# A change to a kernel

A Trainium2 kernel in raw Bass. Each change is traced through the code before it is run; then its result is given, and at the end why.

## The inputs

From the reference program:

~~~python
kernel_name = 'mk_xattn_ffn_d2_seqx_r4_0f458c'
~~~

The reference program's inputs, by name, type and shape:

~~~text
x: float32 [16, 512, 256]
ctx_1024: float32 [16, 1601, 256]
mask_BxS2_if1: int32 [16, 1601]
L0_xattn_q_w: float32 [256, 256]
L0_xattn_q_b: float32 [256]
L0_xattn_k_w: float32 [256, 256]
L0_xattn_k_b: float32 [256]
L0_xattn_v_w: float32 [256, 256]
L0_xattn_v_b: float32 [256]
L0_xattn_o_w: float32 [256, 256]
L0_xattn_o_b: float32 [256]
L0_ffn_wf: float32 [256, 256]
L0_ffn_uf: float32 [256, 256]
L0_ffn_bf: float32 [256]
L0_ffn_wi: float32 [256, 256]
L0_ffn_ui: float32 [256, 256]
L0_ffn_bi: float32 [256]
L0_ffn_wc: float32 [256, 256]
L0_ffn_uc: float32 [256, 256]
L0_ffn_bc: float32 [256]
L0_ffn_wo: float32 [256, 256]
L0_ffn_uo: float32 [256, 256]
L0_ffn_bo: float32 [256]
L0_ffn_in_c: float32 [256]
L1_xattn_W_q: float32 [256, 256]
L1_xattn_b_q: float32 [256]
L1_xattn_W_k: float32 [256, 256]
L1_xattn_b_k: float32 [256]
L1_xattn_W_v: float32 [256, 256]
L1_xattn_b_v: float32 [256]
L1_xattn_W_o: float32 [256, 256]
L1_xattn_b_o: float32 [256]
L1_ffn_Wg: float32 [8, 256]
L1_ffn_W1: float32 [8, 256, 1024]
L1_ffn_b1: float32 [8, 1024]
L1_ffn_W2: float32 [8, 1024, 256]
L1_ffn_b2: float32 [8, 256]
~~~

## The kernel

This version passes the check below. Parts that the changes do not touch are left out, as marked.

~~~python
from contextlib import ExitStack
import numpy as np
import concourse.bass as bass
from concourse import mybir
ACT = mybir.ActivationFunctionType
ALU = mybir.AluOpType
AX = mybir.AxisListType.X
F32 = mybir.dt.float32
F32R = mybir.dt.float32r
BF16 = mybir.dt.bfloat16
I32 = mybir.dt.int32
U32 = mybir.dt.uint32
P = 128
BATCH, SQ, SK, D = 16, 512, 1601, 256
HEADS, HD = 16, 16
GROUP = 4
NG = HEADS // GROUP
STEPS = BATCH * NG
WINDOW = 64
KC = D // P
QT = SQ // P
TOKENS = BATCH * SQ
TILES = TOKENS // P
# ... lines 24 to 27 left out
EXPERTS, TOPK, HID = 8, 2, 1024
# ... lines 29 to 41 left out
class Space:
# ... lines 43 to 45 left out
    def sb(self, name, shape, dt=F32):
        return self.ctx.enter_context(self.nc.sbuf_tensor(f"{self.stage}_{name}", shape, dt))
    def ps(self, name, shape, dt=F32):
# ... lines 49 to 53 left out
    def sems(self, name, n):
        return [self.sem(f"{name}{i}") for i in range(n)]
class Ring:
# ... lines 57 to 63 left out
    def full(self, name, n):
        return n * self.per_pass + self.names.index(name) + 1
    def before(self, name, n):
        k = self.names.index(name)
        same = [i for i in range(self.per_pass) if i % self.banks == k % self.banks]
        earlier = [i for i in same if i < k]
# ... lines 70 to 77 left out
def at_least(eng, sem, value):
    if not (isinstance(value, int) and value <= 0):
        eng.wait_ge(sem, value)
# ... lines 81 to 114 left out
def chain_link(eng, sem, base):
    count = [0]
    def link(ins):
        count[0] += 1
        ins.then_inc(sem, 1)
# ... lines 120 to 143 stand in the diff
        ones = s.sb("ones", [P, 64])
# ... lines 145 to 150 stand in the diff
        rest = [s.sb(f"rest{u}", [P, SQ]) for u in range(UNITS)]
        parts = [[s.sb(f"parts{i}{u}", [P, PART, SQ], BF16) for u in range(UNITS)] for i in range(2)]
        v0 = [s.sb(f"v0{i}", [P, QT, D]) for i in range(2)]
        xn = [s.sb(f"xn{i}", [P, QT, D]) for i in range(2)]
        xnT = [s.sb(f"xnT{i}", [P, KC, SQ]) for i in range(2)]
# ... lines 156 to 158 left out
        const_in, mask_in = s.sem("const_in"), s.sem("mask_in")
        ctx_in, x_rd = s.sems("ctx_in", BUFS), s.sems("x_in", BUFS)
        full, read = s.sem("full"), s.sem("read")
        t_full, t_read = s.sem("t_full"), s.sem("t_read")
        zero_set, half_set, ones_set, ones_out = (
            s.sem("zero_set"), s.sem("half_set"), s.sem("ones_set"), s.sem("ones_out"))
        xbuf_zeroed, dump_in, dump_set = s.sems("xbuf_zeroed", 2), s.sem("dump_in"), s.sem("dump_set")
# ... lines 166 to 187 stand in the diff
                sp.dma_start(t[:, :], d[k]).then_inc(const_in, 16)
            for h in range(2):
                sp.dma_start(bv0[:, h, :], d["bv0"].partition_broadcast(P)).then_inc(const_in, 16)
            sp.dma_start(cos[:, :], d["cos"]).then_inc(const_in, 16)
            sp.dma_start(sin[:, :], d["sin"]).then_inc(const_in, 16)
# ... lines 193 to 197 left out
            def store_parts(n, u):
                sp.wait_ge(low_done[u], n + 1)
                rows = d["k0" if u < 2 else "q0"].rearrange("(b g) r (h k) -> b g (r h) k", g=NG, h=GROUP)[n]
# ... lines 201 to 204 left out
            for n in range(BATCH):
                if n > 0:
                    store_parts(n - 1, 2)
# ... lines 208 to 214 stand in the diff
                if n == 0:
                    sp.wait_ge(rows_done, 2)
                    sp.dma_start(d["bias1"], bias[:, :]).then_inc(rows_out, 16)
# ... lines 218 to 220 left out
            for i in range(2):
                for u in range(UNITS):
# ... lines 223 to 226 left out
        def _(pool):
# ... lines 228 to 232 left out
            def power(n):
                pool.wait_ge(var_done, n + 1)
                nc.gpsimd.tensor_tensor(rstd[:, :], var_eps[:, :], minus_half[:, :], ALU.pow).then_inc(rstd_done, 1)
            def zero_rows(k):
                t, rows = zero[k % 2], slice(k * ZROWS, (k + 1) * ZROWS)
                at_least(pool, xbuf_zeroed[k % 2], 16 * (k // 2))
# ... lines 239 to 249 stand in the diff
                                        ALU.subtract).then_inc(low_done[u], 1)
            power(0)
            pool.wait_ge(ones_set, 1)
# ... lines 253 to 267 stand in the diff
                    pool.wait_ge(zero_set, 2)
# ... lines 269 to 276 stand in the diff
                pool.wait_ge(xbuf_zeroed[i], 16 * ((ZEROS + 1 - i) // 2))
# ... lines 278 to 283 stand in the diff
                    act.wait_ge(parts_out[n % 2][u], 32 * (n // 2))
                nc.scalar.copy(parts[n % 2][u][:, 0, :], whole[u][:, :]).then_inc(high_done[u], 1)
            def mid(n, u):
                act.wait_ge(rest_done[u], n + 1)
                nc.scalar.copy(parts[n % 2][u][:, 1, :], rest[u][:, :]).then_inc(mid_done[u], 1)
            def read_turned(n):
# ... lines 290 to 311 stand in the diff
        def _(dve):
            def measure(n):
                dve.wait_ge(x_rd[n % BUFS], 16 * (n // BUFS + 1))
                for i in range(QT):
                    ins = nc.vector.bn_stats(stats[:, i, :], x_in[n % BUFS][:, i, :])
                ins.then_inc(stats_done, 1)
                dve.wait_ge(stats_done, n + 1)
                for i in range(QT):
                    ins = nc.vector.bn_aggr(mv[:, i, :], stats[:, i, :])
                ins.then_inc(mean_done, 1)
                dve.wait_ge(mean_done, n + 1)
                nc.vector.tensor_scalar(var_eps[:, :], mv[:, :, 1], EPS, None, ALU.add).then_inc(var_done, 1)
            def centre(n):
# ... lines 325 to 327 left out
                for i in range(QT):
                    ins = nc.vector.tensor_scalar(xn[n % 2][:, i, :], x_in[n % BUFS][:, i, :], mv[:, i, 0:1],
                                                  rstd[:, i:i + 1], ALU.subtract, ALU.mult)
                ins.then_inc(xn_done, 1)
            def rest_of(n, u):
                dve.wait_ge(high_done[u], n + 1)
                if n > 0:
# ... lines 335 to 356 stand in the diff
                                            ALU.add).then_inc(read, 1)
            for n in range(2):
                measure(n)
# ... lines 360 to 390 stand in the diff
                for c in range(KC):
                    at_least(pe, t_read, KC * (n - 1) + c + 1)
# ... lines 393 to 427 stand in the diff
        self.n = i * 4 + k
        self.slot, self.par = k % 4, k % 2
        self.turn = i + k // 4
# ... lines 431 to 440 left out
class Eighth:
    def __init__(self, i, k):
        self.i, self.k = i, k
        self.n = i * 8 + k
        self.slot, self.par, self.group = k % 8, k % 2, k % GROUP
        self.turn, self.batch = i + k // 8, i * 2 + k // GROUP
# ... lines 447 to 451 left out
def window_attention(nc, d):
# ... lines 453 to 455 left out
    HQ = GROUP * QT
# ... lines 457 to 459 left out
    UNITS = GROUP
# ... lines 461 to 485 left out
    with ExitStack() as ctx:
        sp_ = Space(nc, ctx, "win")
        sb, ps = sp_.sb, sp_.ps
# ... lines 489 to 505 left out
        sem, sems = sp_.sem, sp_.sems
        const_in, ones_in, pads_set, zeros_set = sem("const_in"), sem("ones_in"), sem("pads_set"), sem("zeros_set")
        stack_in, shift_in = sems("stack_in", STACKS), sems("shift_in", STACKS)
# ... lines 509 to 514 left out
        attn_out = sems("attn_out", 2)
# ... lines 516 to 520 left out
        def _(sp):
# ... lines 522 to 525 left out
            def load(s):
# ... lines 527 to 529 left out
                for parts in (3, 2, 1):
                    rows = parts * HD
                    sp.dma_start(k[at:at + rows, :, :], src[0:rows].rearrange("r (h k) -> r h k", h=GROUP)).then_inc(into, 16)
                    at += rows
                at = 0
                for part, times in ((0, 3), (1, 2), (2, 1)):
                    for _ in range(times):
                        sp.dma_start(q[at:at + HD, :, :].rearrange("r h k -> r (h k)"),
                                     srq[part * HD:(part + 1) * HD]).then_inc(into, 16)
# ... lines 539 to 546 left out
            def window(s, first, left):
                if not first:
                    sp.wait_ge(score_full, UNITS * s.n)
                    sp.sem_inc(carry, 1)
# ... lines 551 to 562 left out
        def _(pool):
            for i in range(2):
                nc.gpsimd.memset(vaug[i][:, :, :, :], 0.0).then_inc(pads_set, 1)
                pool.wait_ge(pads_set, 2 * i + 1)
                nc.gpsimd.memset(vaug[i][:, :, :, HD:HD + 1], 1.0).then_inc(pads_set, 1)
            pool.wait_ge(pads_set, 4)
            def place_values(s):
                pool.wait_ge(value_in, 16 * (s.batch + 1))
                pool.sem_inc(place_start, 1)
# ... lines 572 to 581 left out
        def _(act):
# ... lines 583 to 596 left out
            def window(s, first, left):
                for h in range(GROUP):
                    act.wait_ge(score_full, UNITS * s.n + h + 1)
# ... lines 600 to 609 left out
        def _(dve):
# ... lines 611 to 613 left out
            def item(kind, s, j, number, bank):
                dve.wait_ge(item_full, number + 1)
                if kind == "turn":
                    if not (isinstance(s.n, int) and s.n < 2):
                        b = s.plus(-2)
                        dve.wait_ge(shift_in[b.slot], 16 * (b.turn + 1))
                    nc.vector.tensor_copy(shiftT[s.par][:, :], item_bank[bank][:, :].bitcast(BF16)[:, 0:P]).then_inc(item_read, 1)
# ... lines 621 to 646 left out
        def _(pe):
            pe.wait_ge(const_in, 32)
            def item(kind, s, j, number, bank):
                at_least(pe, item_read, number - 2)
                ps = item_bank[bank]
# ... lines 652 to 656 left out
                if j == 0:
                    pe.wait_ge(stack_in[s.slot], 16 * STACK_DMAS * (s.turn + 1))
# ... lines 659 to 666 left out
            def scores(s, h):
                at_least(pe, exp_done, UNITS * s.n + h - 1)
                ps = score[h % 2]
# ... lines 670 to 678 left out
            def values(s, kt):
                if kt == 0:
                    pe.wait_ge(vaug_done, s.n + 1)
                    at_least(pe, value_read, s.n)
                    pe.wait_ge(exp_done, UNITS * s.n + UNITS)
                for h in range(GROUP):
                    a, z = kt * P, min(kt * P + SPAN, SQ)
                    src = prob[h][s.par][:, kt // 2, kt % 2 * SPAN:kt % 2 * SPAN + z - a]
                    ins = nc.tensor.matmul(value[32 * h:32 * h + 32, a:z], vaug[s.par][:, kt, h, :], src,
                                           start=(kt == 0), stop=True, skip_group_check=True)
                if kt == kts - 1:
                    ins.then_inc(value_done, 1)
            for it in prologue:
                item(*it)
            def window(s, first, left):
                items = window_items(s, left)
                pe.wait_ge(shift_in[s.slot], 16 * (s.turn + 1))
# ... lines 696 to 707 left out
def full_attention(nc, d):
# ... lines 709 to 715 left out
    SCORE_BANKS = 4
# ... lines 717 to 721 left out
    CHUNKS = [(a, min(a + 512, SK)) for a in range(0, SK - 512, 512)] + [(SK - K_LAST - 1, SK)]
    LAST = len(CHUNKS) - 1
    VTILES = [[0, 1], [2, 3], [4, 5], [6, 7], [8, 9], [10], [11], [12]]
    KEY_JOBS = [[("K", c, j) for j in range(4)] for c in range(KC)]
    VALUE_JOBS = [("V", tiles, None) for tiles in VTILES]
    JOBS = [KEY_JOBS[0], VALUE_JOBS[0:4], KEY_JOBS[1], VALUE_JOBS[4:8]]
# ... lines 728 to 732 left out
    EXPS = KT * GROUP
    UNITS = EXPS + 4
# ... lines 735 to 760 left out
        for other in other_halves():
# ... lines 762 to 792 left out
    with ExitStack() as ctx:
        sp_ = Space(nc, ctx, "full")
        sb, ps = sp_.sb, sp_.ps
# ... lines 796 to 802 left out
        high = [sb(f"high{c}", [P, SK], F32R) for c in range(KC)]
# ... lines 804 to 813 left out
        ident = sb("ident", [P, P])
        sem, sems = sp_.sem, sp_.sems
        const_in, ones_in, ones_set, zeros_set = sem("const_in"), sem("ones_in"), sem("ones_set"), sem("zeros_set")
        ctx_in, keep_in, carry = sem("ctx_in"), sem("keep_in"), sem("carry")
        kept_done, high_start, high_done, low_done = sem("kept_done"), sem("high_start"), sem("high_done"), sem("low_done")
        stack_in, shift_in = sems("stack_in", 4), sems("shift_in", 4)
# ... lines 820 to 823 left out
        attn_out = sems("attn_out", 2)
        value_weights_in = sem("value_weights_in")
        CONSTS = 3
# ... lines 827 to 833 left out
        def _(sp):
# ... lines 835 to 839 left out
            sp.dma_start(bk[:, :], d["bk1"]).then_inc(const_in, 16)
            sp.dma_start(ident[:, :], d["ident"]).then_inc(const_in, 16)
# ... lines 842 to 851 left out
            sp.sem_inc(carry, 1)
            load_context(1, 1)
            sp.wait_ge(ones_in, 256)
            def load(s):
                k, q, into = kst[s.slot], qst[s.slot], stack_in[s.slot]
                c = s.slot // 2
                for half_row in range(2):
# ... lines 859 to 863 left out
                    sp.dma_start(k[m + BIAS_ROW:m + BIAS_ROW + 1, :, :],
                                 d["bias1"][s.turn].unsqueeze(0).unsqueeze(0).broadcast_to([1, 2, SK])).then_inc(into, 16)
# ... lines 866 to 931 left out
        def _(act):
            act.wait_ge(const_in, 16 * CONSTS)
            act.wait_ge(ones_set, 2)
            def read_job(number, at, what, b, vpar):
                kind, a, j = what
                act.wait_ge(score_full, number + 1)
                bank = score[number % SCORE_BANKS if isinstance(number, int) else at]
                if kind == "K":
# ... lines 940 to 943 left out
                    nc.scalar.activation(low[a][:, lo:hi], bank[:, 0:hi - lo], ACT.Identity,
                                         bias=bk[:, a:a + 1]).then_inc(score_read, 1)
# ... lines 946 to 1005 left out
        def _(pe):
# ... lines 1007 to 1010 left out
            def job(number, at, what, b, cpar):
                kind, a, j = what
                at_least(pe, score_read, number - SCORE_BANKS + 1)
                bank = score[number % SCORE_BANKS if isinstance(number, int) else at]
                if kind == "K":
                    if a == 0 and j == 0:
                        pe.wait_ge(ctx_in, 16 * (b + 1))
                    lo, hi = KEY_CHUNKS[j]
                    for kc in range(KC):
                        ins = nc.tensor.matmul(bank[:, 0:hi - lo], wk[:, kc, a * P:(a + 1) * P], ctxT[cpar][:, kc, lo:hi],
                                               start=(kc == 0), stop=(kc == KC - 1))
                    ins.then_inc(score_full, 1)
                else:
                    rows = min(P, SK - a[0] * P)
                    for i, t in enumerate(a):
                        for kc in range(KC):
                            ins = nc.tensor.matmul(bank[0:rows, i * D:(i + 1) * D], ctxT[cpar][:, kc, t * P:t * P + rows],
                                                   wv[:, kc, :], start=(kc == 0), stop=(kc == KC - 1))
                    ins.then_inc(score_full, 1)
            def item(kind, s, j, number, bank):
                at_least(pe, item_read, number - 2)
                ps = item_bank[bank]
# ... lines 1033 to 1054 left out
            def values(s, kt):
                rows = min(P, SK - kt * P)
                if kt == 0:
                    at_least(pe, value_read, s.n)
                pe.wait_ge(score_read, unit(s, "exp", GROUP * kt + GROUP - 1) + 1)
                for h in range(GROUP):
                    ins = nc.tensor.matmul(value[32 * h:32 * h + VW, :], vaug[batch_par(s)][0:rows, kt, GROUP * s.slot + h, :],
                                           prob_of(s, h, kt)[0:rows, :], start=(kt == 0), stop=(kt == KT - 1))
                ins.then_inc(value_done, 1)
# ... lines 1064 to 1096 left out
        ins = nc.vector.bn_stats(stats[:, i, :], x[:, i, :])
# ... lines 1098 to 1101 left out
        ins = nc.vector.bn_aggr(mv[:, i, :], stats[:, i, :])
# ... lines 1103 to 1107 left out
        ins = nc.vector.tensor_scalar(xn[:, i, :], x[:, i, :], mv[:, i, 0:1], rstd[:, i:i + 1],
                                      ALU.subtract, ALU.mult)
# ... lines 1110 to 1114 left out
def close_window(nc, d):
    GATES = [(g, m) for m in range(KC) for g in "fic"]
    NGATE = len(GATES)
    EARLY = 4
    BUFS = 3
    dattn = d["attn0"].rearrange("(b g) (h r) q -> b (g h) r q", g=NG, h=GROUP)
    with ExitStack() as ctx:
# ... lines 1122 to 1136 left out
        ident = s.sb("ident", [P, P])
# ... lines 1138 to 1143 left out
        c0 = s.sb("c0", [P, KC])
# ... lines 1145 to 1160 left out
        const_in, half_set, rec_in, raw_in = s.sem("const_in"), s.sem("half_set"), s.sem("rec_in"), s.sem("raw_in")
# ... lines 1162 to 1174 left out
        CONSTS, RECS = 8, 7
# ... lines 1176 to 1292 left out
        def _(dve):
# ... lines 1294 to 1304 left out
            def add(n):
                dve.wait_ge(res_ready, n + 1)
                if n >= BUFS:
                    dve.wait_ge(x_out[n % BUFS], 16 * (n // BUFS))
                for j in range(2):
                    dve.wait_ge(o_full, 2 * n + j + 1)
                    nc.vector.tensor_tensor(x[n % BUFS][:, 2 * j:2 * j + 2, :],
                                            obank[j][:, :].rearrange("p (i f) -> p i f", i=2),
                                            res[n % BUFS][:, 2 * j:2 * j + 2, :], ALU.add).then_inc(o_read, 1)
            def measure(n):
                dve.wait_ge(o_read, 2 * n + 2)
                for i in range(QT):
                    ins = nc.vector.bn_stats(stats[:, i, :], x[n % BUFS][:, i, :])
                ins.then_inc(stats_done, 1)
                dve.wait_ge(stats_done, n + 1)
                for i in range(QT):
                    ins = nc.vector.bn_aggr(mv[:, i, :], stats[:, i, :])
                ins.then_inc(mean_done, 1)
                dve.wait_ge(mean_done, n + 1)
                nc.vector.tensor_scalar(var_eps[:, :], mv[:, :, 1], EPS, None, ALU.add).then_inc(var_done, 1)
# ... lines 1325 to 1404 left out
        def _(pe):
# ... lines 1406 to 1421 left out
            def turn(n):
                pe.wait_ge(xn_done, n + 1)
                for c in range(KC):
                    at_least(pe, z_read, 2 * (n - 1) + c + 1)
                    for i in range(QT):
                        ins = nc.tensor.transpose(tbank[c][:, i * P:(i + 1) * P], xn[n % 2][:, i, c * P:(c + 1) * P], ident[:, :])
                    ins.then_inc(t_full, 1)
# ... lines 1429 to 1444 left out
            def from_x(n, k):
                g, m = GATES[k]
                job = NGATE * n + k
# ... lines 1448 to 1489 left out
def close_attention(nc, d, stage, last):
# ... lines 1491 to 1493 left out
    BUFS = 4
    with ExitStack() as ctx:
# ... lines 1496 to 1512 left out
        ident = s.sb("ident", [P, P])
# ... lines 1514 to 1520 left out
        const_in, half_set = s.sem("const_in"), s.sem("half_set")
# ... lines 1522 to 1528 left out
        CONSTS = 8
# ... lines 1530 to 1616 left out
        def _(dve):
# ... lines 1618 to 1628 left out
            def add(n):
                dve.wait_ge(res_ready, n + 1)
                if n >= BUFS:
                    dve.wait_ge(x_out[n % BUFS], 16 * (n // BUFS))
                for j in range(2):
                    dve.wait_ge(o_full, 2 * n + j + 1)
                    nc.vector.tensor_tensor(x[n % BUFS][:, 2 * j:2 * j + 2, :], obank[j][:, :, :],
                                            res[n % BUFS][:, 2 * j:2 * j + 2, :], ALU.add).then_inc(o_read, 1)
            def measure(n):
                dve.wait_ge(o_read, 2 * n + 2)
                for i in range(QT):
                    ins = nc.vector.bn_stats(stats[:, i, :], x[n % BUFS][:, i, :])
                ins.then_inc(stats_done, 1)
                dve.wait_ge(stats_done, n + 1)
                for i in range(QT):
                    ins = nc.vector.bn_aggr(mv[:, i, :], stats[:, i, :])
                ins.then_inc(mean_done, 1)
                dve.wait_ge(mean_done, n + 1)
                nc.vector.tensor_scalar(var_eps[:, :], mv[:, :, 1], EPS, None, ALU.add).then_inc(var_done, 1)
# ... lines 1648 to 1676 left out
        def _(pe):
# ... lines 1678 to 1701 left out
            def turn(n):
                pe.wait_ge(xn_done, n + 1)
                for c in range(KC):
                    at_least(pe, t_read, 2 * (n - 1) + c + 1)
                    for i in range(QT):
                        ins = nc.tensor.transpose(tbank[c][:, i * P:(i + 1) * P], xn[n % 2][:, i, c * P:(c + 1) * P], ident[:, :])
                    ins.then_inc(t_full, 1)
            def close(n):
                pe.wait_ge(t_read, 2 * n + 2)
                for j in range(ZJOBS):
                    if last:
                        at_least(pe, z_read, n - 1)
                        bank = zbank[n % 2][:, :, :].rearrange("p i f -> p (i f)")
# ... lines 1715 to 1734 left out
def open_full(nc, d):
    BUFS = 4
    with ExitStack() as ctx:
# ... lines 1738 to 1749 left out
        ident = s.sb("ident", [P, P])
        whole = [[s.sb(f"whole{i}{c}", [P, SQ]) for c in range(KC)] for i in range(2)]
# ... lines 1752 to 1755 left out
        const_in, half_set = s.sem("const_in"), s.sem("half_set")
# ... lines 1757 to 1761 left out
        CONSTS = 4
# ... lines 1763 to 1822 left out
        def _(act):
# ... lines 1824 to 1835 left out
            def read_queries(n):
                for c in range(KC):
# ... lines 1838 to 1840 left out
                    nc.scalar.activation(whole[n % 2][c][:, :], qbank[2 * (n % 2) + c][:, :], ACT.Identity,
                                         bias=bq[:, c:c + 1]).then_inc(q_read, 1)
# ... lines 1843 to 1849 left out
        def _(dve):
            def add(n):
                dve.wait_ge(h_done, n + 1)
                dve.wait_ge(x1_in[n % BUFS], 16 * (n // BUFS + 1))
                if n >= BUFS:
                    dve.wait_ge(x2_out[n % BUFS], 16 * (n // BUFS))
                nc.vector.tensor_tensor(x2[n % BUFS][:, :, :], x1[n % BUFS][:, :, :], h[n % 2][:, :, :], ALU.add).then_inc(x2_done, 1)
            def measure(n):
                dve.wait_ge(x2_done, n + 1)
                for i in range(QT):
                    ins = nc.vector.bn_stats(stats[:, i, :], x2[n % BUFS][:, i, :])
                ins.then_inc(stats_done, 1)
                dve.wait_ge(stats_done, n + 1)
                for i in range(QT):
                    ins = nc.vector.bn_aggr(mv[:, i, :], stats[:, i, :])
                ins.then_inc(mean_done, 1)
                dve.wait_ge(mean_done, n + 1)
                nc.vector.tensor_scalar(var_eps[:, :], mv[:, :, 1], EPS, None, ALU.add).then_inc(var_done, 1)
# ... lines 1868 to 1890 left out
        def _(pe):
            pe.wait_ge(const_in, 16 * CONSTS)
# ... lines 1893 to 1907 left out
def route(nc, d):
    CHOICES = TOPK * TILES
    with ExitStack() as ctx:
        s = Space(nc, ctx, "route")
        shape = [P, TILES, EXPERTS]
        both = [P, TOPK, TILES, EXPERTS]
# ... lines 1914 to 1935 left out
        to = s.sb("to", [P, TOPK, TILES])
        to_u = s.sb("to_u", [P, TILES, TOPK], U32)
        before = s.sb("before", [P, P], BF16)
        ones16 = s.sb("ones16", [P, P], BF16)
        BUFS = 4
        xn = [[s.sb(f"xn{k}{i}", [P, QT, XROW]) for i in range(BUFS)] for k in range(TOPK)]
        tail = s.sb("tail", [P, TOPK, TILES, 2])
        const_in, step = s.sem("const_in"), s.sem("step")
# ... lines 1944 to 1946 left out
        xn_in, scattered = s.sems("xn_in", BUFS), s.sems("scattered", BUFS)
        block = ctx.enter_context(nc.Block())
        @block.sync
        def _(sp):
# ... lines 1951 to 1953 left out
            sp.dma_start(before[:, :], d["before"]).then_inc(const_in, 16)
# ... lines 1955 to 1990 left out
        def _(dve):
# ... lines 1992 to 2037 left out
            turned = "p k t -> p t k"
            link(v.tensor_copy(tail[:, :, :, 1], weight[:, :, :]))
            v.tensor_copy(to_u[:, :, :], to[:, :, :].rearrange(turned)).then_inc(routed, 1)
# ... lines 2041 to 2046 left out
def experts(nc, d):
    NC = -(-SLOT_TILES // QT)
    CHUNKS = [(-(-SLOT_TILES * c // NC), -(-SLOT_TILES * (c + 1) // NC)) for c in range(NC)]
    HC = HID // P
    NY = SLOT_TILES
    RING = 4
# ... lines 2053 to 2056 left out
    with ExitStack() as ctx:
# ... lines 2058 to 2078 left out
        ident = s.sb("ident", [P, P])
        const_in, w_in, x_in = s.sem("const_in"), s.sems("w_in", 2), s.sems("x_in", 2)
# ... lines 2081 to 2084 left out
        y_out = s.sems("y_out", 2)
# ... lines 2086 to 2090 left out
        def before(n, par, c):
# ... lines 2092 to 2115 left out
        def _(sp):
            sp.dma_start(ident[:, :], d["ident"]).then_inc(const_in, 16)
            def load_weights(n, par):
                if not (isinstance(n, int) and n == 0):
                    sp.wait_ge(w_low_done, PIECES * n)
                    sp.wait_ge(y_read, NY * n + NY)
                    sp.sem_inc(carry, 1)
# ... lines 2123 to 2126 left out
            def load_rows(n, par, c):
                pg = parity(par, c)
                tiles = CHUNKS[c][1] - CHUNKS[c][0]
                if not (isinstance(n, int) and n == 0 and c < 2):
                    sp.wait_ge(t_full, (n * NC + (c - 1)) * 2)
                    sp.wait_ge(tail_read, n * NC + (c - 1))
                    sp.sem_inc(carry, 1)
# ... lines 2134 to 2145 left out
        def _(pool):
            def read_tail(n, par, c):
                pg, tiles = parity(par, c), CHUNKS[c][1] - CHUNKS[c][0]
                at_least(pool, y_out[pg], scattered_before(n, par, c, pg))
                pool.wait_ge(x_in[pg], before(n, par, c) + 16)
                pool.sem_inc(pool_carry, 1)
                nc.gpsimd.tensor_copy(to_token[pg][:, 0:tiles], x[pg][:, 0:tiles, D])
                nc.gpsimd.tensor_copy(weight[pg][:, 0:tiles], x[pg][:, 0:tiles, D + 1]).then_inc(tail_read, 1)
            def scatter(n, par, c, i):
                pg, number = parity(par, c), NY * n + CHUNKS[c][0] + i
                pool.wait_ge(y_read, number + 2 * NY + 1)
                pool.sem_inc(pool_carry, 1)
                nc.gpsimd.tensor_scalar(y[pg][:, i, :], y[pg][:, i, :], weight[pg][:, i:i + 1], None,
                                        ALU.mult).then_inc(y_weighted, 1)
                pool.wait_ge(y_weighted, number + 1)
                pool.sem_inc(pool_carry, 1)
# ... lines 2162 to 2177 left out
        def _(act):
            act.sem_inc(h_read, 4)
            def high_hidden(n, c, k):
                cols = (CHUNKS[c][1] - CHUNKS[c][0]) * P
                act.wait_ge(h_read, (n * NC + c) * HC + k + 5)
                nc.scalar.copy(h_high[:, k, 0:cols], h[k % RING][:, 0:cols]).then_inc(h_high_done, 1)
            def one(n, par, last):
                act.wait_ge(w_in[par], 32 * (n - par) + 64)
                for c, (a, z) in enumerate(CHUNKS):
                    cols = (z - a) * P
                    for k in range(HC):
                        act.wait_ge(h_full, (n * NC + c) * HC + k + 1)
                        if not (isinstance(n, int) and n == 0 and c == 0 and k < RING):
                            act.wait_ge(h_low_done, (n * NC + c) * HC + k + 1 - RING)
                        nc.scalar.activation(h[k % RING][:, 0:cols], hbank[k % 4][:, 0:cols], ACT.Gelu,
                                             bias=b1[par][:, k:k + 1]).then_inc(h_read, 1)
# ... lines 2194 to 2198 left out
        def _(dve):
            dve.sem_inc(y_read, 2 * NY)
            def split_weights(n, par, j):
# ... lines 2202 to 2204 left out
                nc.vector.tensor_copy(high[par][high_part], raw[part]).then_inc(w_high_done, 1)
# ... lines 2206 to 2223 left out
            def read_rows(n, par, c, i):
                pg, number = parity(par, c), NY * n + CHUNKS[c][0] + i
                bank = (par + CHUNKS[c][0] + i) % 2
                dve.wait_ge(y_full, number + 1)
                nc.vector.tensor_tensor(y_part[bank][:, :], ybank[bank][:, 1, :], b2[par][:, :], ALU.add).then_inc(y_part_done, 1)
                dve.wait_ge(y_part_done, number + 1)
                nc.vector.tensor_tensor(y[pg][:, i, :], ybank[bank][:, 0, :], y_part[bank][:, :], ALU.add).then_inc(y_read, 1)
# ... lines 2231 to 2249 left out
        def _(pe):
            pe.wait_ge(const_in, 16)
            def turn(n, par, c):
                pg = parity(par, c)
                pe.wait_ge(x_in[pg], before(n, par, c) + 16)
                for kc in range(KC):
                    if not (isinstance(n, int) and n == 0 and c == 0):
                        pe.wait_ge(t_read, (n * NC + (c - 1)) * 2 + kc + 1)
                    for i in range(CHUNKS[c][1] - CHUNKS[c][0]):
                        ins = nc.tensor.transpose(tbank[kc][:, i * P:(i + 1) * P], x[pg][:, i, kc * P:(kc + 1) * P], ident[:, :])
                    ins.then_inc(t_full, 1)
            def hidden(n, par, c, k):
# ... lines 2262 to 2264 left out
                for kc in range(KC):
                    high, low = (t[par][:, kc, k * P:(k + 1) * P] for t in (w1_high, w1_low))
                    nc.tensor.matmul(out, high, x_high[pg][:, kc, 0:cols], start=(kc == 0), stop=False)
                    nc.tensor.matmul(out, high, x_low[pg][:, kc, 0:cols], start=False, stop=False)
                    ins = nc.tensor.matmul(out, low, x_high[pg][:, kc, 0:cols], start=False, stop=(kc == KC - 1))
                ins.then_inc(h_full, 1)
            def rows(n, par, c, i):
                bank = ybank[(par + CHUNKS[c][0] + i) % 2]
                pe.wait_ge(y_read, NY * n + CHUNKS[c][0] + i + 2 * NY - 1)
                for hc in range(HC):
# ... lines 2275 to 2277 left out
                    nc.tensor.matmul(bank[:, :, :], h_high[:, hc, i * P:(i + 1) * P], w2_both[par][:, hc, :, :],
                                     start=(hc == 0), stop=False, skip_group_check=True)
                    ins = nc.tensor.matmul(bank[:, 0, :], h_low[:, hc, i * P:(i + 1) * P], w2_both[par][:, hc, 0, :],
                                           start=False, stop=(hc == HC - 1), skip_group_check=True)
                ins.then_inc(y_full, 1)
            turn(0, 0, 0)
            def one(n, par, last):
                pe.wait_ge(w_high_done, PIECES * n + 4)
                pe.wait_ge(w_low_done, PIECES * n + 4)
                for c, (a, z) in enumerate(CHUNKS):
# ... lines 2288 to 2290 left out
                    if not (last and c == NC - 1):
                        turn(*following(n, par, c))
                    if c == 0:
                        pe.wait_ge(w_high_done, PIECES * n + PIECES)
                        pe.wait_ge(w_low_done, PIECES * n + PIECES)
                    for i in range(z - a):
                        rows(n, par, c, i)
# ... lines 2298 to 2304 stand in the diff
    ang = np.arange(SQ, dtype=np.float32)[:, None] * freqs[None, :]
    row = [f for _ in range(2) for f in range(HD) for _ in range(GROUP)]
    cos = np.stack([np.cos(ang[:, f % half]) for f in row]).astype(np.float32)
    sin = np.stack([np.sin(ang[:, f % half]) * (-1 if f < half else 1) for f in row]).astype(np.float32)
    r, c = np.arange(P)[:, None], np.arange(P + WINDOW)[None, :]
    bf16 = mybir.dt.np(BF16)
    near = np.where((r <= c) & (c <= r + WINDOW), 0.0, OUTSIDE)
    first = np.where(c < WINDOW, OUTSIDE, near)
    outside = np.stack([np.concatenate(x, 1) for x in ((first, near), (near, near))], 1).astype(bf16)
    before = (r < np.arange(P)[None, :]).astype(bf16)
# ... lines 2315 to 2321 stand in the diff
        "dump_rows": (TOKENS + np.arange(EXPERTS * SLOTS) % SLOTS).reshape(P, -1).astype(np.float32),
        "expert_no": np.tile(np.arange(EXPERTS, dtype=np.float32), TILES),
    }
def lay_out(i):
    t = lambda a: np.ascontiguousarray(np.asarray(a).T)
    a = {k: np.asarray(v) for k, v in i.items()}
    out = {
# ... lines 2329 to 2347 stand in the diff
    for k in ("f", "i", "c", "o"):
        out["rw" + k] = t(a["L0_ffn_w" + k])
        out["ru" + k] = t(a["L0_ffn_u" + k])
    return {**out, **shape_constants()}
SCRATCH = {
    "q1": ([BATCH, NG, 2, 64, SQ], F32),
    "k0": ([STEPS, PART * HD, GROUP * SQ], BF16), "q0": ([STEPS, PART * HD, GROUP * SQ], BF16),
# ... lines 2355 to 2369 left out
def build(nc, d):
    for name, (shape, dt) in SCRATCH.items():
        d[name] = nc.dram_tensor(f"scratch_{name}", shape, dt, kind="Internal").ap()
# ... lines 2373 to 2385 left out
~~~

## The check

Each version is built for the chip and then run in the instruction-level simulator with its race detector on. The run must end, and the outputs must be finite and agree with the reference within bounds. A version can fail by a data race, a semaphore race, a deadlock, NaN or inf, wrong values, a read of memory that it has not written, or a refusal by the build. The simulator fills memory that was never written with NaN and refuses most reads of bytes that still belong to an earlier tile.

## Change 1, to the kernel above

~~~diff
--- before.py
+++ after.py
@@ -120,24 +120,31 @@
         eng.wait_ge(sem, base + count[0])
     return link, count
 def project_context(nc, d):
-    JOBS = ["R0a", "R0b", "R1a", "R1b", "W0", "W1", "R2a", "R2b", "R3a", "R3b"]
-    NJOB = len(JOBS)
     RING = 6
     UNITS = 4
     BUFS = 4
-    def job(name, n):
-        return NJOB * n + JOBS.index(name)
+    JOBS = []
+    for n in range(BATCH):
+        JOBS += [("R", n, 0), ("R", n, 1)]
+        if n > 0:
+            JOBS += [("X", n - 1, 2), ("X", n - 1, 3)]
+        JOBS += [("W", n, 0), ("W", n, 1), ("X", n, 0), ("X", n, 1), ("R", n, 2), ("R", n, 3)]
+    JOBS += [("X", BATCH - 1, 2), ("X", BATCH - 1, 3)]
+    NUMBER = {what: k for k, what in enumerate(JOBS)}
+    def job(kind, n, u):
+        return NUMBER[kind, n, u]
     with ExitStack() as ctx:
         s = Space(nc, ctx, "ctxp")
         bank = [s.ps(f"bank{i}", [P, 512]) for i in range(RING)]
         tbank = [s.ps(f"tbank{i}", [P, 512]) for i in range(KC)]
         ctxT = [s.sb(f"ctxT{i}", [P, KC, SQ]) for i in range(BUFS)]
         x_in = [s.sb(f"x{i}", [P, QT, D]) for i in range(BUFS)]
-        w = {k: s.sb(k, [P, KC, D]) for k in ("wk0", "wk0p", "wv0", "wq0", "wq0p")}
-        b = {k: s.sb(k, [P, KC]) for k in ("bk0", "bk0p", "bq0", "bq0p")}
+        w = {k: s.sb(k, [P, KC, D]) for k in ("wk0", "wv0", "wq0")}
+        b = {k: s.sb(k, [P, KC]) for k in ("bk0", "bq0")}
         bv0 = s.sb("bv0", [P, 2, D])
         cos, sin = s.sb("cos", [P, SQ]), s.sb("sin", [P, SQ])
         ident = s.sb("ident", [P, P])
+        partner = s.sb("partner", [P, P])
         ZROWS = 8
         zero = [s.sb(f"zero{i}", [P, ZROWS, XROW]) for i in range(2)]
         dump = s.sb("dump", [P, EXPERTS * SLOTS // P])
@@ -145,6 +152,7 @@
         mask = s.sb("mask", [BATCH, SK], I32)
         bias = s.sb("bias", [BATCH, SK])
         keep = s.sb("keep", [BATCH, SK])
+        plain = [s.sb(f"plain{u}", [P, SQ]) for u in range(UNITS)]
         turned = [s.sb(f"turned{u}", [P, SQ]) for u in range(UNITS)]
         other = [s.sb(f"other{u}", [P, SQ]) for u in range(UNITS)]
         whole = [s.sb(f"whole{u}", [P, SQ]) for u in range(UNITS)]
@@ -166,22 +174,24 @@
         rows_done, rows_out = s.sem("rows_done"), s.sem("rows_out")
         whole_done, high_done, rest_done, mid_done, low_done = (
             s.sems(k, UNITS) for k in ("whole_done", "high_done", "rest_done", "mid_done", "low_done"))
+        plain_done, turned_done = (s.sems(k, UNITS) for k in ("plain_done", "turned_done"))
         parts_out = [s.sems(f"parts_out{i}", UNITS) for i in range(2)]
         v0_out = s.sems("v0_out", 2)
-        CONSTS = 5 + 4 + 2 + 2 + 1
+        CONSTS = 3 + 2 + 2 + 2 + 2
         block = ctx.enter_context(nc.Block())
         @block.sync
         def _(sp):
             def loads(n):
                 k = n % BUFS
                 if n >= BUFS:
-                    sp.wait_ge(full, job("W1", n - BUFS) + 1)
+                    sp.wait_ge(full, job("W", n - BUFS, 1) + 1)
                     sp.wait_ge(xn_done, n - BUFS + 1)
                 sp.dma_start(x_in[k][:, :, :], d["x"][n].rearrange("(i p) f -> p i f", p=P)).then_inc(x_rd[k], 16)
                 sp.dma_start(ctxT[k][:, :, :],
                              d["ctxT"][n].rearrange("(c p) k -> p c k", p=P)[:, :, 0:SQ]).then_inc(ctx_in[k], 16)
             loads(0)
             sp.dma_start(ident[:, :], d["ident"]).then_inc(const_in, 16)
+            sp.dma_start(partner[:, :], d["partner"]).then_inc(const_in, 16)
             for k, t in w.items():
                 sp.dma_start(t[:, :, :], d[k].rearrange("(c p) n -> p c n", p=P)).then_inc(const_in, 16)
             for k, t in b.items():
@@ -208,7 +218,7 @@
                     store_parts(n - 1, 3)
                 if n + BUFS < BATCH:
                     loads(n + BUFS)
-                sp.wait_ge(read, job("W1", n) + 1)
+                sp.wait_ge(read, job("W", n, 1) + 1)
                 sp.dma_start(d["v0"][n].rearrange("(i p) f -> p i f", p=P), v0[n % 2][:, :, :]).then_inc(v0_out[n % 2], 16)
                 store_parts(n, 0)
                 store_parts(n, 1)
@@ -239,11 +249,10 @@
                 nc.gpsimd.tensor_copy(t[:, :, D], dump[:, rows]).then_inc(dump_set, 1)
                 pool.wait_ge(dump_set, k + 1)
                 pool.dma_start(d["xbuf"].rearrange("(p r) f -> p r f", p=P)[:, rows, :], t[:, :, :]).then_inc(xbuf_zeroed[k % 2], 16)
-            def add(n, u):
-                pool.wait_ge(read, job(f"R{u}b", n) + 1)
-                if n > 0:
-                    pool.wait_ge(rest_done[u], n)
-                nc.gpsimd.tensor_tensor(whole[u][:, :], turned[u][:, :], other[u][:, :], ALU.add).then_inc(whole_done[u], 1)
+            def times_cos(n, u):
+                pool.wait_ge(plain_done[u], n + 1)
+                at_least(pool, whole_done[u], n)
+                nc.gpsimd.tensor_tensor(turned[u][:, :], plain[u][:, :], cos[:, :], ALU.mult).then_inc(turned_done[u], 1)
             def low(n, u):
                 pool.wait_ge(mid_done[u], n + 1)
                 nc.gpsimd.tensor_tensor(parts[n % 2][u][:, 2, :], rest[u][:, :], parts[n % 2][u][:, 1, :],
@@ -253,15 +262,17 @@
             pool.dma_start(d["ones1"].rearrange("(p f) -> p f", p=P), ones[:, :]).then_inc(ones_out, 16)
             power(1)
             ZEROS = EXPERTS * SLOTS // P // ZROWS
+            pool.wait_ge(const_in, 16 * CONSTS)
             for n in range(BATCH):
-                add(n, 0)
+                times_cos(n, 0)
+                times_cos(n, 1)
+                if n + 2 < BATCH:
+                    power(n + 2)
                 if n > 0:
                     low(n - 1, 2)
-                add(n, 1)
-                if n > 0:
                     low(n - 1, 3)
-                if n + 2 < BATCH:
-                    power(n + 2)
+                times_cos(n, 2)
+                times_cos(n, 3)
                 low(n, 0)
                 low(n, 1)
                 if n == 0:
@@ -269,8 +280,6 @@
                     pool.wait_ge(dump_in, 16)
                 for k in range(n * ZEROS // BATCH, (n + 1) * ZEROS // BATCH):
                     zero_rows(k)
-                add(n, 2)
-                add(n, 3)
             low(BATCH - 1, 2)
             low(BATCH - 1, 3)
             for i in range(2):
@@ -278,6 +287,13 @@
             pool.wait_ge(ones_out, 16)
         @block.scalar
         def _(act):
+            def read_plain(n, u):
+                bias_of, c = "bk0" if u < 2 else "bq0", u % 2
+                j = job("R", n, u)
+                act.wait_ge(full, j + 1)
+                at_least(act, turned_done[u], n)
+                nc.scalar.activation(plain[u][:, :], bank[j % RING][:, :], ACT.Identity,
+                                     bias=b[bias_of][:, c:c + 1]).then_inc(plain_done[u], 1)
             def high(n, u):
                 act.wait_ge(whole_done[u], n + 1)
                 if n >= 2:
@@ -290,22 +306,28 @@
                 for c in range(KC):
                     act.wait_ge(t_full, KC * n + c + 1)
                     if n >= 2:
-                        act.wait_ge(full, job("R3b", n - 2) + 1)
+                        act.wait_ge(full, job("R", n - 2, 3) + 1)
                     nc.scalar.copy(xnT[n % 2][:, c, :], tbank[c][:, :]).then_inc(t_read, 1)
             read_turned(0)
+            act.wait_ge(const_in, 16 * CONSTS)
             for n in range(BATCH):
-                high(n, 0)
+                read_plain(n, 0)
+                read_plain(n, 1)
                 if n > 0:
+                    high(n - 1, 2)
+                    high(n - 1, 3)
                     mid(n - 1, 2)
-                high(n, 1)
-                if n > 0:
                     mid(n - 1, 3)
-                mid(n, 0)
                 if n + 1 < BATCH:
                     read_turned(n + 1)
+                high(n, 0)
+                high(n, 1)
+                read_plain(n, 2)
+                read_plain(n, 3)
+                mid(n, 0)
                 mid(n, 1)
-                high(n, 2)
-                high(n, 3)
+            high(BATCH - 1, 2)
+            high(BATCH - 1, 3)
             mid(BATCH - 1, 2)
             mid(BATCH - 1, 3)
         @block.vector
@@ -335,22 +357,25 @@
                     dve.wait_ge(low_done[u], n)
                 nc.vector.tensor_tensor(rest[u][:, :], whole[u][:, :], parts[n % 2][u][:, 0, :],
                                         ALU.subtract).then_inc(rest_done[u], 1)
-            def turn(n, u):
-                kb, kp = ("bk0", "bk0p") if u < 2 else ("bq0", "bq0p")
-                c = u % 2
-                if n > 0:
-                    dve.wait_ge(whole_done[u], n)
-                for side, to, bias_of, table in (("a", turned, kb, cos), ("b", other, kp, sin)):
-                    j = job(f"R{u}{side}", n)
-                    dve.wait_ge(full, j + 1)
-                    nc.vector.scalar_tensor_tensor(
-                        out=to[u][:, :], in0=bank[j % RING][:, :], scalar=b[bias_of][:, c:c + 1],
-                        in1=table[:, :], op0=ALU.add, op1=ALU.mult).then_inc(read, 1)
+            def times_sin(n, u):
+                bias_of, c = "bk0" if u < 2 else "bq0", u % 2
+                j = job("R", n, u)
+                dve.wait_ge(full, j + 1)
+                nc.vector.scalar_tensor_tensor(
+                    out=other[u][:, :], in0=bank[j % RING][:, :], scalar=b[bias_of][:, c:c + 1],
+                    in1=sin[:, :], op0=ALU.add, op1=ALU.mult).then_inc(read, 1)
+            def add(n, u):
+                j = job("X", n, u)
+                dve.wait_ge(full, j + 1)
+                dve.wait_ge(turned_done[u], n + 1)
+                nc.vector.tensor_tensor(whole[u][:, :], bank[j % RING][:, :], turned[u][:, :], ALU.add).then_inc(whole_done[u], 1)
+                dve.wait_ge(whole_done[u], n + 1)
+                dve.sem_inc(read, 1)
             def values(n):
                 if n >= 2:
                     dve.wait_ge(v0_out[n % 2], 16 * (n // 2))
                 for t in range(2):
-                    j = job(f"W{t}", n)
+                    j = job("W", n, t)
                     dve.wait_ge(full, j + 1)
                     nc.vector.tensor_tensor(v0[n % 2][:, 2 * t:2 * t + 2, :],
                                             bank[j % RING][:, :].rearrange("p (i f) -> p i f", i=2), bv0[:, :, :],
@@ -360,31 +385,40 @@
                 centre(n)
             dve.wait_ge(const_in, 16 * CONSTS)
             for n in range(BATCH):
-                turn(n, 0)
+                times_sin(n, 0)
+                times_sin(n, 1)
+                if n > 0:
+                    add(n - 1, 2)
+                    add(n - 1, 3)
+                if n + 2 < BATCH:
+                    measure(n + 2)
+                values(n)
                 if n > 0:
                     rest_of(n - 1, 2)
                     rest_of(n - 1, 3)
-                if n + 2 < BATCH:
-                    measure(n + 2)
-                turn(n, 1)
-                rest_of(n, 0)
-                values(n)
+                add(n, 0)
+                add(n, 1)
                 if n + 2 < BATCH:
                     centre(n + 2)
+                rest_of(n, 0)
                 rest_of(n, 1)
                 if n == 0:
                     dve.wait_ge(mask_in, 16)
                     nc.vector.tensor_scalar(bias[:, :], mask[:, :], 0.0, MASKED, ALU.is_equal, ALU.mult).then_inc(rows_done, 1)
                     nc.vector.tensor_scalar(keep[:, :], mask[:, :], 0.0, None, ALU.not_equal).then_inc(rows_done, 1)
-                turn(n, 2)
-                turn(n, 3)
+                times_sin(n, 2)
+                times_sin(n, 3)
+            add(BATCH - 1, 2)
+            add(BATCH - 1, 3)
             rest_of(BATCH - 1, 2)
             rest_of(BATCH - 1, 3)
         @block.tensor
         def _(pe):
-            def start_job(name, n):
-                j = job(name, n)
+            def start_job(kind, n, u):
+                j = job(kind, n, u)
                 at_least(pe, read, j - RING + 1)
+                if j >= RING and JOBS[j - RING][0] == "R":
+                    pe.wait_ge(plain_done[JOBS[j - RING][2]], JOBS[j - RING][1] + 1)
                 return bank[j % RING]
             def transposes(n):
                 pe.wait_ge(xn_done, n + 1)
@@ -393,35 +427,44 @@
                     for i in range(QT):
                         ins = nc.tensor.transpose(tbank[c][:, i * P:(i + 1) * P], xn[n % 2][:, i, c * P:(c + 1) * P], ident[:, :])
                     ins.then_inc(t_full, 1)
-            def turned_pair(n, u, moving):
-                for side in "ab":
-                    name = f"R{u}{side}"
-                    weights = w[("wk0" if u < 2 else "wq0") + ("p" if side == "b" else "")]
-                    ps, c = start_job(name, n), u % 2
-                    for kc in range(KC):
-                        ins = nc.tensor.matmul(ps[:, :], weights[:, kc, c * P:(c + 1) * P], moving[:, kc, :],
-                                               start=(kc == 0), stop=(kc == KC - 1))
-                    ins.then_inc(full, 1)
+            def rows_of(n, u, moving):
+                weights, c = w["wk0" if u < 2 else "wq0"], u % 2
+                ps = start_job("R", n, u)
+                for kc in range(KC):
+                    ins = nc.tensor.matmul(ps[:, :], weights[:, kc, c * P:(c + 1) * P], moving[:, kc, :],
+                                           start=(kc == 0), stop=(kc == KC - 1))
+                ins.then_inc(full, 1)
+            def partner_rows(n, u):
+                ps = start_job("X", n, u)
+                pe.wait_ge(read, job("R", n, u) + 1)
+                nc.tensor.matmul(ps[:, :], partner[:, :], other[u][:, :], start=True, stop=True).then_inc(full, 1)
             pe.wait_ge(const_in, 16 * CONSTS)
             transposes(0)
             for n in range(BATCH):
                 context = ctxT[n % BUFS]
                 pe.wait_ge(ctx_in[n % BUFS], 16 * (n // BUFS + 1))
                 for u in (0, 1):
-                    turned_pair(n, u, context)
+                    rows_of(n, u, context)
+                if n > 0:
+                    partner_rows(n - 1, 2)
+                    partner_rows(n - 1, 3)
                 for t in range(2):
-                    ps = start_job(f"W{t}", n)
+                    ps = start_job("W", n, t)
                     for i in range(2):
                         at = (2 * t + i) * P
                         for kc in range(KC):
                             ins = nc.tensor.matmul(ps[:, i * D:(i + 1) * D], context[:, kc, at:at + P], w["wv0"][:, kc, :],
                                                    start=(kc == 0), stop=(kc == KC - 1))
                     ins.then_inc(full, 1)
+                partner_rows(n, 0)
+                partner_rows(n, 1)
                 if n + 1 < BATCH:
                     transposes(n + 1)
                 pe.wait_ge(t_read, KC * n + KC)
                 for u in (2, 3):
-                    turned_pair(n, u, xnT[n % 2])
+                    rows_of(n, u, xnT[n % 2])
+            partner_rows(BATCH - 1, 2)
+            partner_rows(BATCH - 1, 3)
 class Step:
     def __init__(self, i, k):
         self.i, self.k = i, k
@@ -2298,7 +2341,7 @@
             expert_passes(pe, one)
 ORDER = [16 * (4 * g + h) + f for g in range(NG) for f in range(HD) for h in range(GROUP)]
 ORDER1 = [16 * (4 * g + 2 * j + m) + f for g in range(NG) for m in range(2) for f in range(HD) for j in range(2)]
-PARTNER = [16 * (4 * g + h) + (f + 8) % HD for g in range(NG) for f in range(HD) for h in range(GROUP)]
+PARTNER = [64 * g + GROUP * ((f + 8) % HD) + h for g in range(2) for f in range(HD) for h in range(GROUP)]
 def shape_constants():
     half = HD // 2
     freqs = (np.float32(1.0) / np.float32(10000.0) ** (np.arange(half, dtype=np.float32) / np.float32(half))).astype(np.float32)
@@ -2315,7 +2358,7 @@
     spread = (8 * np.arange(KC)[None, :, None] + np.arange(P)[None, None, :] // HD == np.arange(HEADS)[:, None, None])
     return {
         "spread": spread.astype(np.float32),
-        "cos": cos, "sin": sin, "ident": np.eye(P, dtype=np.float32),
+        "cos": cos, "sin": sin[PARTNER], "partner": np.eye(P, dtype=np.float32)[PARTNER], "ident": np.eye(P, dtype=np.float32),
         "ident16": np.eye(P, dtype=bf16), "outside": outside, "before": before,
         "ones16": np.ones((P, P), bf16), "ones_rows": np.ones((PART, GROUP * SQ), bf16),
         "tails": np.stack([P * np.arange(TILES)[None, :] + np.arange(P)[:, None], np.zeros((P, TILES))], 2).astype(np.float32),
@@ -2329,19 +2372,17 @@
         "x": a["x"], "ctxT": np.ascontiguousarray(a["ctx_1024"].transpose(0, 2, 1)), "mask": a["mask_BxS2_if1"],
         "wk1": t(a["L1_xattn_W_k"][ORDER1]), "wv1": t(a["L1_xattn_W_v"]), "wq1": t(a["L1_xattn_W_q"][ORDER1]),
         "wo1": t(a["L1_xattn_W_o"]),
-        "wk0": t(a["L0_xattn_k_w"][ORDER]), "wk0p": t(a["L0_xattn_k_w"][PARTNER]),
-        "wq0": t(a["L0_xattn_q_w"][ORDER]), "wq0p": t(a["L0_xattn_q_w"][PARTNER]),
+        "wk0": t(a["L0_xattn_k_w"][ORDER]), "wq0": t(a["L0_xattn_q_w"][ORDER]),
         "wv0": t(a["L0_xattn_v_w"]), "wo0": t(a["L0_xattn_o_w"]),
         "bk1": a["L1_xattn_b_k"][ORDER1], "bq1": a["L1_xattn_b_q"][ORDER1], "bv1": a["L1_xattn_b_v"], "bo1": a["L1_xattn_b_o"],
-        "bk0": a["L0_xattn_k_b"][ORDER], "bk0p": a["L0_xattn_k_b"][PARTNER],
-        "bq0": a["L0_xattn_q_b"][ORDER], "bq0p": a["L0_xattn_q_b"][PARTNER],
+        "bk0": a["L0_xattn_k_b"][ORDER], "bq0": a["L0_xattn_q_b"][ORDER],
         "bv0": a["L0_xattn_v_b"], "bo0": a["L0_xattn_o_b"],
         "wg": t(a["L1_ffn_Wg"]), "w1": a["L1_ffn_W1"], "b1": a["L1_ffn_b1"], "w2": a["L1_ffn_W2"], "b2": a["L1_ffn_b2"],
         "c0": a["L0_ffn_in_c"],
     }
     for k in ("f", "i", "c"):
         out["rb" + k] = a["L0_ffn_b" + k]
-    for k in ("bk1", "bq1", "bv1", "bk0", "bk0p", "bq0", "bq0p", "rbf", "rbi", "rbc", "c0"):
+    for k in ("bk1", "bq1", "bv1", "bk0", "bq0", "rbf", "rbi", "rbc", "c0"):
         out[k] = t(out[k].reshape(KC, P))
     out["b1"] = np.ascontiguousarray(out["b1"].reshape(EXPERTS, HID // P, P).transpose(0, 2, 1))
     out["rbo"] = a["L0_ffn_bo"]
~~~

### Trace

1. Hunks in order.
- `JOBS` becomes a flat list of (kind, n, u) with a `NUMBER` lookup. Weights `wk0p`, `wq0p` and two biases go. SBUF `partner` and `plain[u]` arrive.
- Semaphores `plain_done[u]` and `turned_done[u]` arrive, and `CONSTS` changes. SP waits use the new job numbers.
- Pool: `add` goes and `times_cos` (plain × cos → `turned`) arrives.
- ACT: `read_plain` reads `bank[j % RING]` into `plain[u]`, and the loop is reordered.
- DVE: `turn` goes. `times_sin` (bank → `other[u]`) and `add` (X bank + `turned` → `whole`) arrive, with `dve.sem_inc(read, 1)`.
- PE: `rows_of` and `partner_rows` replace `turned_pair`, and `start_job` gains a `plain_done` wait.
- Host: `PARTNER`, `sin[PARTNER]`, `partner`, and fewer inputs.

2. Do the job numbers match PE and DVE order? For n=0: R00=0, R01=1, W0=2, W1=3, X00=4, X01=5, R02=6, R03=7. For n=1: R10=8, R11=9, X02=10, X03=11, W=12,13, X10=14, X11=15, R12=16, R13=17. PE issues in this order. DVE runs `times_sin` 0,1, `add(n-1,2)`, `add(n-1,3)`, `values`, `add(n,0)`, `add(n,1)`, `times_sin` 2,3. Both sequences agree, and the tail (two X jobs of the last batch) agrees too.

3. Constants: `ident`, `partner`, three weights, two biases, `bv0` twice, `cos` and `sin` make 11. `CONSTS = 3 + 2 + 2 + 2 + 2` is 11. Pool and ACT now wait for `const_in` before touching `cos` or the biases.

4. Mathematics. `PARTNER` maps 64g+4f+h to 64g+4((f+8)%16)+h, an involution, so `partner` is symmetric. The X matmul gives out[m] = other[PARTNER[m]]. With `sin[PARTNER]`, other[k] carries sin of row PARTNER[k], so out[m] = row PARTNER[m] × sin[m]. This is the old second term, bias included. `ORDER` lays the rows out as 64g+4f+h, and a 128-row chunk holds two g. The values agree.

5. Can `dve.sem_inc(read, 1)` run early? The sequencer executes it without waiting for datapath completion, but `dve.wait_ge(whole_done[u], n + 1)` stands before it, and that increment is attached to the add. Earlier DVE work in the FIFO precedes that completion. The count of `read` therefore stays in job order.

6. SBUF reuse.
- `other[u]`: `times_sin(n,u)` waits for `full` at R(n,u), which is after X(n-1,u) in PE order, and matmuls complete in order. The partner matmul waits `read >= job(R)+1`.
- `plain[u]`: ACT waits `turned_done[u] >= n`.
- `turned[u]`: Pool waits `whole_done[u] >= n`.
- `whole[u]`: the earlier readers are `high(n-1,u)`, whose `high_done` gates `rest_of(n-1,u)`, and that `rest_of`, earlier on DVE than `add(n,u)` with completed waits on later adds between. The removed Pool wait on `rest_done` is covered that way.
- `rest[u]` keeps its `low_done` wait.

7. Deadlock, first trip. PE issues jobs 0 to 3; X00 needs `read >= 1`, from `times_sin(0,0)`. ACT's `read_turned(0)` needs only `transposes(0)`; `read_plain` 0,1 follow. Pool `times_cos` 0,1 feed `add(0,0)`, and `power(2)` needs `measure(2)`, which DVE runs before the adds. `read_turned(1)` needs `transposes(1)`, after X01. `high(0,0)` then frees `rest_of(0,0)`. `read_plain(0,2)` needs R02, which needs `t_read >= 2`. The chain moves.

8. Middle trip, n=1. X02 (j=10) needs `read >= 7`, from `times_sin(0,2)`, after `rest_of(0,1)`. W10 (j=12) reuses job 6's bank and needs `plain_done[2] >= 1`, given by `read_plain(0,2)` in the previous trip. `mid(0,2)` waits on `rest_of(0,2)`, after `values(1)`, whose W jobs need nothing from that point of ACT. Last trip: `add(15,2)`, `high(15,2)`, `rest_of`, `mid` and `low` run in turn. No cycle appears.

9. PSUM reuse. The write to `bank[j % RING]` waits for DVE through `read` and, where the bank's earlier job was an R job, for ACT through `plain_done`. The X and W banks have DVE as sole reader. Write-after-read is closed.

10. Who reads an R bank, and are the readers ordered with each other? ACT has `act.wait_ge(full, j + 1)`, `at_least(act, turned_done[u], n)`, then `nc.scalar.activation(plain[u][:, :], bank[j % RING][:, :], ...)`. DVE has `dve.wait_ge(full, j + 1)`, then `scalar_tensor_tensor` with `in0=bank[j % RING][:, :]`. Both take all 128 partitions and all 512 columns of one bank. For j=0 both are released by `full` reaching 1. Neither `times_sin` waits on `plain_done`, nor does `read_plain` wait on `read`. The old code had DVE alone on these banks.

11. Could another chain separate them? For u=0 at n=0 ACT waits only for `read_turned(0)`, `const_in` and `full`; DVE waits for its prologue, `const_in` and `full`. After a start skew, both can stand at `full` for R10, j=8, with `turned_done[0] >= 1` long met. Nothing links the two reads on any trip. The Trainium skill's PSUM page says two different engines on one bank × quadrant at once raise `PSUM_COLLISION`, with ScalarE-read against VectorE-read included, and that colliding readers mostly get wrong data. The suspicion stands.

12. Remaining places. Growth is plain 8 KiB plus partner 0.5 KiB, less two weights at 2 KiB and two small biases, about 4.5 KiB. Summing the visible buffers gives about 180 KiB against roughly 208. Operands are legal: Pool touches only SBUF, each DVE instruction has one PSUM input, and the X matmul fills one 2 KiB bank.

13. Weighing. Values, counts, waits and space close. The one open place is the unordered pair of reads by ACT and DVE on each R bank, met from the first R jobs onward. The remaining doubt is whether the detector holds read against read to the bank rule. The forecast is a PSUM bank conflict, reported as a data race.

Verdict before the run: it fails with a data race (chance of passing: 30 in 100).

### Result

The version failed with a data race.

~~~text
PsumBankConflict: PSUM bank conflict (core 0): DVE READ(ctxp_bank0) and the earlier Activation READ(ctxp_bank0) both use PSUM bank 0, partitions 0-31, and nothing orders them: the earlier instruction is Activation instruction #3 and engine DVE is only synchronized with Activation instructions through #0.
Prior Instruction I-796 : ACT Activation wait:S[ctxp_full]>=1 out=[dt.float32@ctxp_plain0_set:[[512, 128], [1, 512]]] in=[dt.float32@ctxp_bank0_set:[[512, 128], [1, 512]], dt.float32@ctxp_bk0_set:[[2, 128], [1, 1]], 1, 0] func=ActivationFunctionType.Identity  update:S[ctxp_plain_done0]++1
Current Instruction I-1421 : DVE TensorScalarPtr wait:S[ctxp_full]>=1 out=[dt.float32@ctxp_other0_set:[[512, 128], [1, 512]]] in=[dt.float32@ctxp_bank0_set:[[512, 128], [1, 512]], dt.float32@ctxp_bk0_set:[[2, 128], [1, 1]], dt.float32@ctxp_sin_set:[[512, 128], [1, 512]]] op0=AluOpType.add reverse0=False op1=AluOpType.mult reverse1=False apply_transpose=False is_tensor_scalar_addr=False is_scalar_tensor_tensor=True is_tensor_tensor_scan=False negate_second_output=False  update:S[ctxp_read]++1
~~~

## Trying a fix

Steps 10 and 11 found this: I-796 is `read_plain(0, 0)`, I-1421 `times_sin(0, 0)`, both released by `ctxp_full >= 1` on `ctxp_bank0`. DVE must wait for `plain_done[u]` before reading; ACT's read precedes its dependent work already. W, X and `tbank` banks have one reader each.

~~~diff
--- before.py
+++ after.py
@@ -362,4 +362,5 @@
                 j = job("R", n, u)
                 dve.wait_ge(full, j + 1)
+                dve.wait_ge(plain_done[u], n + 1)
                 nc.vector.scalar_tensor_tensor(
                     out=other[u][:, :], in0=bank[j % RING][:, :], scalar=b[bias_of][:, c:c + 1],
~~~

Each R bank is now read by ACT, then by DVE, for every n and u. The new risk is a cycle: `read_plain(n, 0)` stands behind mids that need earlier `rest_of` calls, and `read_plain(n, 2)` behind `read_turned(n + 1)` and highs that need earlier DVE adds. Each points backwards on DVE, so none closes. No buffer or count changes; a hidden second fault remains possible. Chance of passing: 87 in 100.

The patched version passed the check.

The pass confirms that the new wait orders the reported pair on every R bank and that it closes no cycle; the patched version was not run on a chip. The patch cures the fault. It gives up the overlap of the two reads of the same bank, and `times_sin(n, u)` now also waits for whatever stands before `read_plain(n, u)` on ACT. DVE may still read one R bank while ACT reads the next. The `plain_done` wait in `start_job` is now implied by its `read` count.

## Why change 1 failed

The rule that decides the case is the Trainium skill's PSUM page: two engines may not touch one bank × quadrant at once, reads against reads included. In the kernel before the change only DVE read these banks, in `turn` and `values`, so no order between engines reading them was needed.

A chip would be harmed too whenever the two reads overlap: the same page measures ScalarE-read with VectorE-read raising `PSUM_COLLISION`, with colliding readers mostly getting wrong data. This kernel on a chip was not run.

The trace in hindsight. Steps 10 and 11 decided it. Step 9 closed write-after-read alone and left the reader pair to step 10. Step 13's doubt, "whether the detector holds read against read to the bank rule", is settled: it does. Step 12's "about 180 KiB" cannot be recounted exactly, because `XROW`, `SLOTS`, `PART` and a few lines are left out; with `XROW` near `D` and `PART` at 3 the printed buffers come to nearer 170 KiB, which also fits. The finding of no cycle in steps 7 and 8 was not tested by the failing run, which reports the conflict first; the patched version, which has one wait more, ran to its end.

To carry over. When a change gives one bank × quadrant of PSUM a second reader on another engine, look for a wait, or a chain of waits, that orders the two reads, as for any other two accesses by two engines there; a shared wait on the matmul's semaphore orders each after the write but not against the other.
